# A change to a kernel

A Trainium2 kernel in Tile for eight cores. Each change is traced through the code before it is run; then its result is given, and at the end why.

## The inputs

From the reference program:

~~~python
kernel_name = 'mk_xattn_ffn_d1_seqx_r8_b92c80'
~~~

The reference program's inputs, by name, type and shape, before any split over the cores:

~~~text
x: bfloat16 [64, 64, 256]
ctx_2048: bfloat16 [64, 64, 256]
L0_xattn_Wq: bfloat16 [256, 256]
L0_xattn_Wk: bfloat16 [64, 256]
L0_xattn_Wv: bfloat16 [64, 256]
L0_xattn_Wfc: bfloat16 [256, 256]
L0_xattn_bfc: bfloat16 [256]
L0_ffn_gate_w: bfloat16 [8, 256]
L0_ffn_w1: bfloat16 [8, 256, 352]
L0_ffn_w2: bfloat16 [8, 176, 256]
L0_ffn_sw1: bfloat16 [176, 256]
L0_ffn_sw2: bfloat16 [176, 256]
L0_ffn_sw3: bfloat16 [256, 176]
~~~

## The kernel

This version passes the check below. Lines that stand in the diff are not repeated here, as marked.

~~~python
# ... lines 1 to 6 stand in the diff
F32 = mybir.dt.float32
BF16 = mybir.dt.bfloat16
U32 = mybir.dt.uint32
ALU = mybir.AluOpType
ACT = mybir.ActivationFunctionType
AX = mybir.AxisListType
ENG = mybir.EngineType
EPS = 1e-5
def input_shard_spec():
    sh = (("core_a", "core_b", "hbm"), None, None)
    return {"x": sh, "ctx_2048": sh}
def kernel(tc, ins, outs):
    nc = tc.nc
    out = outs[0]
    V, S, T, G = nc.vector, nc.scalar, nc.tensor, nc.gpsimd
    p = np.arange(128)
    f32c = np.zeros((128, 16), np.float32)
# ... lines 24 to 30 stand in the diff
        wp = es.enter_context(tc.tile_pool(name="wp", bufs=1))
        ap_ = es.enter_context(tc.tile_pool(name="ap", bufs=1))
        hp_ = es.enter_context(tc.tile_pool(name="hp", bufs=2))
        ps = es.enter_context(tc.tile_pool(name="ps", bufs=1, space=bass.MemoryType.PSUM))
        def bs(name, shape=(128, 512), dt=F32):
            return ps.tile(list(shape), dt, name=name, tag="s", bufs=6)
        def bm(name, shape=(128, 512), dt=F32):
            return ps.tile(list(shape), dt, name=name, tag="m", bufs=2)
        recv = [ap_.tile([128, 8, 256], BF16, name=f"recv{c}") for c in range(4)]
        xs = ap_.tile([128, 4, 256], BF16, name="xs")
        cs = ap_.tile([128, 4, 256], BF16, name="cs")
        ident = cp.tile([128, 128], BF16, name="ident")
        fc = cp.tile([128, 16], F32, name="fc")
        wq = wp.tile([128, 2, 256], BF16, name="wq")
        wkv = wp.tile([128, 256], BF16, name="wkv")
        wfc = wp.tile([128, 2, 256], BF16, name="wfc")
        bfc = cp.tile([128, 256], BF16, name="bfc")
        gw = wp.tile([8, 256], BF16, name="gw")
        swa = wp.tile([128, 2, 256], BF16, name="swa")
        swb = wp.tile([112, 256], BF16, name="swb")
        sw3 = wp.tile([128, 2, 176], BF16, name="sw3")
        w1 = wp.tile([128, 8, 2, 352], BF16, name="w1")
        w2 = wp.tile([128, 11, 256], BF16, name="w2")
        w1p = wp.tile([128, 2, 2, 11, 8, 16], BF16, name="w1p")
# ... lines 55 to 99 stand in the diff
            rs2 = ap_.tile([128, 4], F32, name="rs2")
            def stats(c0, c1, src, mv, rs):
                for c in range(c0, c1):
                    st = hp_.tile([128, 6], F32, name="st")
                    V.bn_stats(out=st[:], in_=src[:, c, :])
                    V.bn_aggr(out=mv[:, c, :], in_=st[:])
                ve = hp_.tile([128, c1 - c0], F32, name="ve")
                V.tensor_scalar_add(ve[:], mv[:, c0:c1, 1], EPS)
                G.tensor_tensor(out=rs[:, c0:c1], in0=ve[:], in1=nhalf[:, 0:c1 - c0], op=ALU.pow)
            def norm(c, src, dst, mv, rs):
                V.tensor_scalar(out=dst[:, c, :], in0=src[:, c, :], scalar1=mv[:, c, 0:1], scalar2=rs[:, c:c + 1],
                                op0=ALU.subtract, op1=ALU.mult)
            ctxT = ap_.tile([128, 2, 512], BF16, name="ctxT")
            kT = ap_.tile([128, 2, 512], BF16, name="kT")
            km = ap_.tile([128, 2, 8, 4, 64], BF16, name="km")
            xn = ap_.tile([128, 4, 256], BF16, name="xn")
            xnT = ap_.tile([128, 2, 512], BF16, name="xnT")
            xT = ap_.tile([128, 2, 512], BF16, name="xT")
            qT = ap_.tile([128, 2, 512], BF16, name="qT")
            wkT = wp.tile([128, 2, 8, 4, 8], BF16, name="wkT")
            wvT = wp.tile([128, 2, 64], BF16, name="wvT")
            wqT = wp.tile([128, 2, 256], BF16, name="wqT")
            def transp(pt, src, c0, c1):
                for c in range(c0, c1):
                    for k in range(2):
                        T.transpose(pt[:, k, (c - c0) * 128:(c - c0 + 1) * 128],
                                    src[:, c, k * 128:(k + 1) * 128], ident[:])
            def ctx_t(c0, c1):
                n = (c1 - c0) * 128
                pt = bs("pctx", (128, 2, n), BF16)
                transp(pt, cs, c0, c1)
                S.copy(ctxT[:, :, c0 * 128:c1 * 128], pt[:])
            def kproj(c0, c1):
                n = (c1 - c0) * 128
                sl = slice(c0 * 128, c1 * 128)
                pk = bs("pk", (128, 2, n))
                for t in range(2):
                    for k in range(2):
# ... lines 138 to 160 stand in the diff
                transp(pt, xn, c0, c1)
                V.tensor_copy(xnT[:, :, c0 * 128:c1 * 128], pt[:])
            def qproj(c0, c1):
                n = (c1 - c0) * 128
                sl = slice(c0 * 128, c1 * 128)
                pq = bs("pq", (128, 2, n))
                for t in range(2):
                    for k in range(2):
                        T.matmul(pq[:, t, :], lhsT=wqT[:, k, t * 128:(t + 1) * 128], rhs=xnT[:, k, sl],
                                 start=(k == 0), stop=(k == 1))
                S.copy(qT[:, :, sl], pq[:])
            def x_t(c0, c1, eng):
                n = (c1 - c0) * 128
                pt = bm("pxT", (128, 2, n), BF16)
                transp(pt, xs, c0, c1)
                eng(xT[:, :, c0 * 128:c1 * 128], pt[:])
            isq = 1.0 / float(np.sqrt(8.0))
            PT = ap_.tile([128, 4, 4, 2, 2, 2, 64], BF16, name="PT")
            rec = ap_.tile([128, 4, 32], F32, name="rec")
            x2 = ap_.tile([128, 4, 256], F32, name="x2")
            x2n = ap_.tile([128, 4, 256], BF16, name="x2n")
            x2nT = ap_.tile([128, 2, 512], BF16, name="x2nT")
            tl = ap_.tile([128, 4, 8], F32, name="tl")
            wfcT = wp.tile([128, 2, 256], BF16, name="wfcT")
            gT = wp.tile([128, 2, 8], BF16, name="gT")
            bfcT = wp.tile([128, 2, 128], BF16, name="bfcT")
            gwh = wp.tile([128, 2, 8], BF16, name="gwh")
            gwl = wp.tile([128, 2, 8], BF16, name="gwl")
            sgn = wp.tile([128, 8], F32, name="sgn")
            sc = {}
            def scores(units):
                for u in units:
                    sc[u] = bs("sc", (128, 2, 2, 2, 64))
                for t in range(2):
                    for jh in range(2):
                        for b in range(2):
                            for u in units:
                                c, r = divmod(u, 4)
                                tok = c * 128 + b * 64
                                T.matmul(sc[u][:, t, jh, b, :],
                                         lhsT=km[32 * r:32 * r + 32, t, 2 * c + b, 2 * jh:2 * jh + 2, :].rearrange("p j q -> p (j q)"),
                                         rhs=qT[32 * r:32 * r + 32, t, tok:tok + 64], start=True, stop=True)
            def exps(units):
                for u in units:
                    c, r = divmod(u, 4)
                    S.activation(PT[:, c, r].rearrange("p t jh b q -> p (t jh b q)"),
                                 sc[u][:].rearrange("p t jh b q -> p (t jh b q)"), ACT.Exp, scale=isq)
            st_ = {}
            def pvs(c):
                po = bm("po", (128, 8, 2, 2, 9))
                for g in range(8):
                    for jh in range(2):
                        for b in range(2):
                            T.matmul(po[64 * b:64 * b + 64, g, jh], lhsT=PT[:, c, g % 4, g // 4, jh, b, :],
                                     rhs=vbd[:, 2 * c + b, g], start=True, stop=True)
                pov = po[:].rearrange("p g jh jp e -> p (g jh jp) e")
                V.reciprocal(rec[:, c, :], pov[:, :, 8])
                ao = hp_.tile([128, 32, 8], BF16, name="ao")
# ... lines 219 to 249 stand in the diff
                eng(x2nT[:, :, c * 128:(c + 1) * 128], p2[:])
            mx = ap_.tile([128, 4, 8], F32, name="mx")
            ix = ap_.tile([128, 4, 8], U32, name="ix")
            dd = ap_.tile([128, 4, 8], F32, name="dd")
            th = ap_.tile([128, 4, 8], F32, name="th")
            ee = ap_.tile([128, 4, 8], F32, name="ee")
            zz = ap_.tile([128, 4], F32, name="zz")
            tt = ap_.tile([128, 4], F32, name="tt")
            ixf = ap_.tile([128, 4, 2], F32, name="ixf")
            oh = ap_.tile([128, 2, 4, 8], F32, name="oh")
            cw = ap_.tile([128, 4, 8], F32, name="cw")
            cwx = ap_.tile([128, 4, 8, 16], BF16, name="cwx")
            cwb = ap_.tile([128, 512], BF16, name="cwb")
            def router1(c0, c1):
                n = c1 - c0
                cl = slice(c0, c1)
                for c in range(c0, c1):
                    V.max(mx[:, c, :], tl[:, c, :])
                    V.max_index(ix[:, c, :], mx[:, c, :], tl[:, c, :])
                V.tensor_tensor(out=dd[:, cl], in0=mx[:, cl], in1=mx[:, cl, 0:1].broadcast_to([128, n, 8]),
                                op=ALU.subtract)
                V.tensor_tensor(out=dd[:, cl], in0=dd[:, cl], in1=rs2[:, cl].unsqueeze(2).broadcast_to([128, n, 8]),
                                op=ALU.mult)
                S.activation(th[:, cl], dd[:, cl], ACT.Tanh, scale=0.5)
                V.tensor_copy(ixf[:, cl], ix[:, cl, 0:2])
                for k in range(2):
                    V.tensor_tensor(out=oh[:, k, cl], in0=ixf[:, cl, k:k + 1].broadcast_to([128, n, 8]),
                                    in1=fc[:, 4:12].unsqueeze(1).broadcast_to([128, n, 8]), op=ALU.is_equal)
            def router2(c0, c1):
                n = c1 - c0
                cl = slice(c0, c1)
                V.tensor_scalar(out=ee[:, cl], in0=th[:, cl], scalar1=-1.0, scalar2=1.0, op0=ALU.mult, op1=ALU.add)
                V.reciprocal(ee[:, cl], ee[:, cl])
                V.scalar_tensor_tensor(out=ee[:, cl], in0=th[:, cl], scalar=1.0, in1=ee[:, cl],
                                       op0=ALU.add, op1=ALU.mult)
                V.tensor_reduce(zz[:, cl], ee[:, cl], axis=AX.X, op=ALU.add)
                V.tensor_tensor(out=tt[:, cl], in0=ee[:, cl, 0], in1=ee[:, cl, 1], op=ALU.add)
                V.scalar_tensor_tensor(out=tt[:, cl], in0=zz[:, cl], scalar=1e-20, in1=tt[:, cl],
                                       op0=ALU.mult, op1=ALU.add)
                V.reciprocal(tt[:, cl], tt[:, cl])
                for k in range(2):
                    V.tensor_tensor(out=oh[:, k, cl], in0=oh[:, k, cl], in1=ee[:, cl, k:k + 1].broadcast_to([128, n, 8]),
                                    op=ALU.mult)
                V.tensor_tensor(out=cw[:, cl], in0=oh[:, 0, cl], in1=oh[:, 1, cl], op=ALU.add)
                for c in range(c0, c1):
                    V.tensor_scalar_mul(cwx[:, c], cw[:, c].unsqueeze(2).broadcast_to([128, 8, 16]), tt[:, c:c + 1])
                pcw = bm("pcw", (128, n * 128), BF16)
# ... lines 297 to 307 stand in the diff
                        l = w1p[:, k, w, t].rearrange("p e i -> p (e i)")
                    else:
                        l = swaT[:, w, k, :]
                    T.matmul(dst, lhsT=l, rhs=x2nT[:, k, sl], start=(k == 0), stop=(k == 1))
            def up(ts, c0, c1, pool_mul):
                n = (c1 - c0) * 128
                nt = len(ts)
                sl = slice(c0 * 128, c1 * 128)
                gu = bs("gu", (128, 2, nt, n))
                if ts == [12]:
                    for k in range(2):
                        T.matmul(gu[0:112, 0, 0, :], lhsT=swbT[:, k, :], rhs=x2nT[:, k, sl], start=(k == 0), stop=(k == 1))
                    sg = hp_.tile([128, nt, n], BF16, name="sg", bufs=4)
                    S.activation(sg[0:48], gu[0:48, 0], ACT.Silu)
                    V.tensor_tensor(out=hT[0:48, 12, sl], in0=sg[0:48, 0], in1=gu[64:112, 0, 0], op=ALU.mult)
                    return
                for w in range(2):
                    for i, t in enumerate(ts):
                        up_mm(gu[:, w, i, :], t, w, sl)
                sg = hp_.tile([128, nt, n], BF16, name="sg", bufs=4)
                S.activation(sg[:], gu[:, 0], ACT.Silu)
                if ts[0] >= 11:
                    V.tensor_tensor(out=hT[:, ts[0], sl].unsqueeze(1), in0=sg[:], in1=gu[:, 1], op=ALU.mult)
                    return
                hu = hp_.tile([128, nt, n], BF16, name="hu", bufs=4)
                V.tensor_tensor(out=hu[:], in0=sg[:], in1=gu[:, 1], op=ALU.mult)
                eng = G if pool_mul else V
                eng.tensor_tensor(out=hT[:, ts[0]:ts[0] + nt, sl], in0=hu[:],
                                  in1=cwb[:, sl].unsqueeze(1).broadcast_to([128, nt, n]), op=ALU.mult)
            def down(py, ci, c, t, first, last):
                sl = slice(c * 128, (c + 1) * 128)
                r = w2[:, t, :] if t < 11 else (sw3aT[:] if t == 11 else sw3bT[:])
                T.matmul(py[:, ci, :], lhsT=hT[:, t, sl], rhs=r, start=first, stop=last)
            ov = out.rearrange("(r c b) s d -> c (b s) r d", r=8, c=4)
            def send(py, ci, c):
                V.tensor_tensor(out=recv[c][:, 0, :], in0=py[:, ci, :], in1=x2[:, c, :], op=ALU.add)
                for arm in tc.SwitchCoreId([ENG.Pool, ENG.SP], n=256):
                    rank = arm.logical % 8
                    if rank == 0:
                        if c == 0:
                            cc.wait_entry_barrier(synchronizes=[r[:] for r in recv])
                        cc.wait_inc(cc.sems[c], inc_total(arm), acquire=[recv[c][:]])
                        nc.sync.dma_start(out=ov[c], in_=recv[c][:])
                    else:
                        dst = PhysicalAddress.from_phys(
                            logical_to_physical_core_id(arm.logical - rank, arm.node_id_4), node_id=arm.node_id_4)
                        cc.remote_dma(recv[c][:, rank, :], recv[c][:, 0, :], remote_sem=cc.sems[c],
                                      pid=dst.pnc, routing_id=dst.rid,
# ... lines 356 to 364 stand in the diff
            for k in range(2):
                T.transpose(pkv[:, k, :], wkv[:, k * 128:(k + 1) * 128], ident[:])
# ... lines 367 to 527 stand in the diff
    d = logical_to_physical_core_id(base, arm.node_id_4)
    n = 0
    for r in range(1, 8):
        s = logical_to_physical_core_id(base + r, arm.node_id_4)
        n += bin(get_dma_mask_from_physical(s, d)).count("1")
    return n
~~~

## The check

Each version is built for the chip and then run in the instruction-level simulator with its race detector on. The run must end, and the outputs must be finite and agree with the reference within bounds. A version can fail by a data race, a semaphore race, a deadlock, NaN or inf, wrong values, a read of memory that it has not written, or a refusal by the build. The simulator fills memory that was never written with NaN and refuses most reads of bytes that still belong to an earlier tile. Tile gives a tile its slot at its first write; tiles of one tag take their slots in the order in which the code first writes them, while other ready work may be reordered; a deadlock over slots is found when the kernel is built.

## Change 1, to the kernel above

~~~diff
--- before.py
+++ after.py
@@ -1,6 +1,5 @@
 import contextlib
 import numpy as np
-import ml_dtypes
 import concourse.bass as bass
 from concourse import mybir
 from concourse.libnrt import logical_to_physical_core_id, PhysicalAddress, get_dma_mask_from_physical
@@ -24,7 +23,6 @@
     for j in range(4):
         f32c[:, j] = ((p % 32) // 8 == j)
     f32c[:, 4:12] = np.arange(8)[None, :]
-    ident_d = nc.inline_tensor(np.eye(128, dtype=ml_dtypes.bfloat16), "ident_c")
     f32c_d = nc.inline_tensor(f32c, "f32_c")
     with contextlib.ExitStack() as es:
         cp = es.enter_context(tc.tile_pool(name="cp", bufs=1))
@@ -55,45 +53,51 @@
         xv = ins["x"].rearrange("(c b) s d -> (b s) c d", b=2)
         cv = ins["ctx_2048"].rearrange("(c b) s d -> (b s) c d", b=2)
         es.enter_context(tc.manual_schedule(engines={ENG.PE, ENG.Activation, ENG.DVE, ENG.Pool, ENG.SP}))
+        def w1_load(e):
+            nc.sync.dma_start(out=w1[:, e:e + 2].rearrange("p e k n -> p (e k) n"),
+                              in_=ins["L0_ffn_w1"][e:e + 2].rearrange("e (k p) n -> p (e k) n", p=128))
         nc.sync.dma_start(out=xs[:, 0, :], in_=xv[:, 0, :])
-        nc.scalar.dma_start(out=ident[:], in_=ident_d[:, :])
         nc.scalar.dma_start(out=cs[:, 0, :], in_=cv[:, 0, :])
-        nc.sync.dma_start(out=wkv[0:64, :], in_=ins["L0_xattn_Wk"][:, :])
-        nc.sync.dma_start(out=wkv[64:128, :], in_=ins["L0_xattn_Wv"][:, :])
-        nc.scalar.dma_start(out=wq[:], in_=ins["L0_xattn_Wq"].rearrange("(t p) i -> p t i", p=128))
+        S.preload_act_table(ACT.Exp)
         nc.sync.dma_start(out=xs[:, 1, :], in_=xv[:, 1, :])
+        nc.scalar.dma_start(out=wkv[0:64, :], in_=ins["L0_xattn_Wk"][:, :])
+        nc.scalar.dma_start(out=wkv[64:128, :], in_=ins["L0_xattn_Wv"][:, :])
+        nc.sync.dma_start(out=wq[:], in_=ins["L0_xattn_Wq"].rearrange("(t p) i -> p t i", p=128))
         nc.scalar.dma_start(out=cs[:, 1, :], in_=cv[:, 1, :])
         nc.sync.dma_start(out=xs[:, 2:4, :], in_=xv[:, 2:4, :])
         nc.sync.dma_start(out=cs[:, 2:4, :], in_=cv[:, 2:4, :])
         nc.sync.dma_start(out=wfc[:], in_=ins["L0_xattn_Wfc"].rearrange("(t p) i -> p t i", p=128))
-        S.preload_act_table(ACT.Exp)
-        nc.gpsimd.dma_start(out=fc[:], in_=f32c_d[:, :])
-        nc.gpsimd.dma_start(out=gw[:], in_=ins["L0_ffn_gate_w"][:, :])
-        nc.gpsimd.dma_start(out=bfc[:], in_=ins["L0_xattn_bfc"][:].unsqueeze(0).broadcast_to([128, 256]))
+        nc.sync.dma_start(out=bfc[:], in_=ins["L0_xattn_bfc"][:].unsqueeze(0).broadcast_to([128, 256]))
         for e in range(0, 8, 2):
-            nc.sync.dma_start(out=w1[:, e:e + 2].rearrange("p e k n -> p (e k) n"),
-                              in_=ins["L0_ffn_w1"][e:e + 2].rearrange("e (k p) n -> p (e k) n", p=128))
-        nc.sync.dma_start(out=w2[:].rearrange("p t h -> p (t h)"),
-                          in_=ins["L0_ffn_w2"].rearrange("e (i t) h -> (e i) (t h)", t=11))
+            w1_load(e)
+        nc.sync.dma_start(out=gw[:], in_=ins["L0_ffn_gate_w"][:, :])
+        for e in range(8):
+            nc.sync.dma_start(out=w2[16 * e:16 * e + 16], in_=ins["L0_ffn_w2"][e].rearrange("(t i) h -> i t h", i=16))
         nc.sync.dma_start(out=swa[:, 0, :], in_=ins["L0_ffn_sw1"][0:128, :])
         nc.sync.dma_start(out=swa[:, 1, :], in_=ins["L0_ffn_sw2"][0:128, :])
         nc.sync.dma_start(out=sw3[:], in_=ins["L0_ffn_sw3"].rearrange("(t p) i -> p t i", p=128))
         nhalf = cp.tile([128, 4], F32, name="nhalf")
         avg = cp.tile([128, 128], BF16, name="avg")
         nones = cp.tile([128, 128], BF16, name="nones")
+        vbd = ap_.tile([128, 8, 8, 2, 9], BF16, name="vbd")
+        hT = ap_.tile([128, 13, 512], BF16, name="hT")
+        sw3bT = wp.tile([128, 256], BF16, name="sw3bT")
         G.memset(nhalf[:], -0.5)
-        vbd = ap_.tile([128, 8, 8, 2, 9], BF16, name="vbd")
-        G.memset(vbd[:], 0.0)
+        G.memset(ident[:], 0.0)
+        G.affine_select(out=ident[:], in_=ident[:], pattern=[[-1, 128]], base=0, channel_multiplier=1,
+                        compare_op=ALU.not_equal, fill=1.0)
+        nc.gpsimd.dma_start(out=fc[:], in_=f32c_d[:, :])
+        V.memset(vbd[:], 0.0)
         for jp in range(2):
-            G.memset(vbd[64 * jp:64 * jp + 64, :, :, jp, 8:9], 1.0)
-        G.memset(avg[:], 1.0 / 128)
-        G.memset(nones[:], -1.0)
-        G.memset(swb[:], 0.0)
-        nc.gpsimd.dma_start(out=swb[0:48, :], in_=ins["L0_ffn_sw1"][128:176, :])
-        nc.gpsimd.dma_start(out=swb[64:112, :], in_=ins["L0_ffn_sw2"][128:176, :])
-        with tc.collective(
-            replica_groups=[list(range(8))], shared_outs=[r[:] for r in recv], sems=4
-        ) as cc:
+            V.memset(vbd[64 * jp:64 * jp + 64, :, :, jp, 8:9], 1.0)
+        V.memset(avg[:], 1.0 / 128)
+        V.memset(nones[:], -1.0)
+        V.memset(swb[:], 0.0)
+        V.memset(hT[:, 12, :], 0.0)
+        V.memset(sw3bT[:], 0.0)
+        nc.sync.dma_start(out=swb[0:48, :], in_=ins["L0_ffn_sw1"][128:176, :])
+        nc.sync.dma_start(out=swb[64:112, :], in_=ins["L0_ffn_sw2"][128:176, :])
+        if True:
             mv1 = ap_.tile([128, 4, 2], F32, name="mv1")
             mv2 = ap_.tile([128, 4, 2], F32, name="mv2")
             rs1 = ap_.tile([128, 4], F32, name="rs1")
@@ -138,23 +142,23 @@
                         T.matmul(pk[:, t, :], lhsT=wkT[:, k, 4 * t:4 * t + 4].rearrange("p a b c -> p (a b c)"),
                                  rhs=ctxT[:, k, sl], start=(k == 0), stop=(k == 1))
                 S.copy(kT[:, :, sl], pk[:])
+            def kmask(c0, c1):
+                sl = slice(c0 * 128, c1 * 128)
                 nb = 2 * (c1 - c0)
-                for t in range(2):
-                    for j in range(4):
-                        V.tensor_scalar_mul(km[:, t, 2 * c0:2 * c1, j, :],
-                                            kT[:, t, sl].rearrange("p (b q) -> p b q", b=nb), fc[:, j:j + 1])
+                for j in range(4):
+                    V.tensor_scalar_mul(km[:, :, 2 * c0:2 * c1, j, :],
+                                        kT[:, :, sl].rearrange("p t (b q) -> p t b q", b=nb), fc[:, j:j + 1])
             def vproj(c0, c1):
-                nb = 2 * (c1 - c0)
-                pv = bs("pv", (128, nb, 64))
-                for b in range(nb):
-                    tok = c0 * 128 + b * 64
+                pv = bs("pv", (128, c1 - c0, 64))
+                for c in range(c0, c1):
+                    for k in range(2):
+                        T.matmul(pv[:, c - c0, :], lhsT=ctxT[:, k, c * 128:(c + 1) * 128],
+                                 rhs=wvT[:, k, :], start=(k == 0), stop=(k == 1))
+                vv = vbd[:].rearrange("p (c b) g jp e -> p c b g jp e", b=2)
+                for b in range(2):
                     for jp in range(2):
-                        for k in range(2):
-                            T.matmul(pv[64 * jp:64 * jp + 64, b, :], lhsT=ctxT[:, k, tok:tok + 64],
-                                     rhs=wvT[:, k, :], start=(k == 0), stop=(k == 1))
-                for jp in range(2):
-                    V.tensor_copy(vbd[64 * jp:64 * jp + 64, 2 * c0:2 * c1, :, jp, 0:8],
-                                  pv[64 * jp:64 * jp + 64].rearrange("p b (g d) -> p b g d", g=8))
+                        V.tensor_copy(vv[64 * jp:64 * jp + 64, c0:c1, b, :, jp, 0:8],
+                                      pv[64 * b:64 * b + 64].rearrange("p c (g d) -> p c g d", g=8))
             def xn_t(c0, c1):
                 n = (c1 - c0) * 128
                 pt = bs("pxn", (128, 2, n), BF16)
@@ -219,31 +223,38 @@
                 V.tensor_tensor(out=ao[:], in0=pov[:, :, 0:8],
                                 in1=rec[:, c, :].unsqueeze(2).broadcast_to([128, 32, 8]), op=ALU.mult)
                 st_[c] = ao
-            def tail1(c, eng):
+            aTs = ap_.tile([128, 4, 2, 128], BF16, name="aTs")
+            def tail_a(c, eng):
                 ao = st_[c]
                 pa = bm("pa", (128, 2, 128), BF16)
                 for k in range(2):
                     T.transpose(pa[:, k, :], ao[:, 16 * k:16 * k + 16].rearrange("p a d -> p (a d)"), ident[:])
-                aT = hp_.tile([128, 2, 128], BF16, name="aT")
-                eng(aT[:], pa[:])
-                px = bm("px", (128, 264))
-                T.matmul(px[:, 0:256], lhsT=avg[:], rhs=bfc[:], start=True, stop=False)
-                for k in range(2):
-                    T.matmul(px[:, 0:256], lhsT=aT[:, k, :], rhs=wfcT[:, k, :], start=False, stop=(k == 1))
-                sl = slice(c * 128, (c + 1) * 128)
-                for k in range(2):
-                    T.matmul(px[:, 256:264], lhsT=xT[:, k, sl], rhs=gT[:, k, :], start=(k == 0), stop=False)
-                for k in range(2):
-                    T.matmul(px[:, 256:264], lhsT=bfcT[:, k, :], rhs=gT[:, k, :], start=False, stop=False)
-                for k in range(2):
-                    T.matmul(px[:, 256:264], lhsT=aT[:, k, :], rhs=gwl[:, k, :], start=False, stop=False)
-                for k in range(2):
-                    T.matmul(px[:, 256:264], lhsT=aT[:, k, :], rhs=gwh[:, k, :], start=False, stop=(k == 1))
-                V.tensor_tensor(out=x2[:, c, :], in0=px[:, 0:256], in1=xs[:, c, :], op=ALU.add)
+                eng(aTs[:, c], pa[:])
+            def tail_b(c):
+                px = bm("px", (128, 256))
+                T.matmul(px[:], lhsT=avg[:], rhs=bfc[:], start=True, stop=False)
+                for k in range(2):
+                    T.matmul(px[:], lhsT=aTs[:, c, k, :], rhs=wfcT[:, k, :], start=False, stop=(k == 1))
+                V.tensor_tensor(out=x2[:, c, :], in0=px[:], in1=xs[:, c, :], op=ALU.add)
                 stats(c, c + 1, x2, mv2, rs2)
-                V.scalar_tensor_tensor(out=tl[:, c, :], in0=sgn[:], scalar=mv2[:, c, 0:1], in1=px[:, 256:264],
-                                       op0=ALU.mult, op1=ALU.add)
+            def tail_c(c):
                 norm(c, x2, x2n, mv2, rs2)
+            def logits(c0, c1):
+                pl = bm("pl", (128, 2, 8))
+                for c in range(c0, c1):
+                    sl = slice(c * 128, (c + 1) * 128)
+                    o = pl[:, c - c0, :]
+                    for k in range(2):
+                        T.matmul(o, lhsT=xT[:, k, sl], rhs=gT[:, k, :], start=(k == 0), stop=False)
+                    for k in range(2):
+                        T.matmul(o, lhsT=bfcT[:, k, :], rhs=gT[:, k, :], start=False, stop=False)
+                    for k in range(2):
+                        T.matmul(o, lhsT=aTs[:, c, k, :], rhs=gwl[:, k, :], start=False, stop=False)
+                    for k in range(2):
+                        T.matmul(o, lhsT=aTs[:, c, k, :], rhs=gwh[:, k, :], start=False, stop=(k == 1))
+                for c in range(c0, c1):
+                    V.scalar_tensor_tensor(out=tl[:, c, :], in0=sgn[:], scalar=mv2[:, c, 0:1], in1=pl[:, c - c0, :],
+                                           op0=ALU.mult, op1=ALU.add)
             def tail2(c, eng):
                 p2 = bm("p2", (128, 2, 128), BF16)
                 transp(p2, x2n, c, c + 1)
@@ -297,11 +308,9 @@
                 for c in range(c0, c1):
                     T.transpose(pcw[:, (c - c0) * 128:(c - c0 + 1) * 128], cwx[:, c].rearrange("p e i -> p (e i)"), ident[:])
                 S.copy(cwb[:, c0 * 128:c1 * 128], pcw[:])
-            hT = ap_.tile([128, 13, 512], BF16, name="hT")
             swaT = wp.tile([128, 2, 2, 128], BF16, name="swaT")
             swbT = wp.tile([128, 2, 112], BF16, name="swbT")
             sw3aT = wp.tile([128, 256], BF16, name="sw3aT")
-            sw3bT = wp.tile([128, 256], BF16, name="sw3bT")
             def up_mm(dst, t, w, sl):
                 for k in range(2):
                     if t < 11:
@@ -356,9 +365,32 @@
                                       dma_engine_mask=get_dma_mask_from_physical(arm.pa.phys, dst.phys))
             def w1_perm(e, k):
                 G.tensor_copy(w1p[:, k, :, :, e, :],
-                              w1[:, e, k, :].rearrange("p (w i t) -> p w t i", w=2, t=11))
-            G.memset(hT[:, 12, :], 0.0)
-            G.memset(sw3bT[:], 0.0)
+                              w1[:, e, k, :].rearrange("p (w t i) -> p w t i", w=2, t=11))
+            def gate_weights():
+                pg = bm("pg", (128, 2, 8 + 128), BF16)
+                for k in range(2):
+                    T.transpose(pg[:, k, 0:8], gw[:, k * 128:(k + 1) * 128], ident[0:8, 0:8])
+                for k in range(2):
+                    T.transpose(pg[:, k, 8:136], bfc[:, k * 128:(k + 1) * 128], ident[:])
+                V.tensor_copy(gT[:], pg[:, :, 0:8])
+                V.tensor_copy(bfcT[:], pg[:, :, 8:136])
+            def gate_fold():
+                pgw = bm("pgw", (128, 3, 8))
+                for k in range(2):
+                    for o in range(2):
+                        T.matmul(pgw[:, k, :], lhsT=wfc[:, o, k * 128:(k + 1) * 128], rhs=gT[:, o, :],
+                                 start=(o == 0), stop=(o == 1))
+                for k in range(2):
+                    T.matmul(pgw[:, 2, :], lhsT=nones[:], rhs=gT[:, k, :], start=(k == 0), stop=(k == 1))
+                V.tensor_copy(gwh[:], pgw[:, 0:2, :])
+                V.tensor_copy(sgn[:], pgw[:, 2, :])
+                V.tensor_tensor(out=gwl[:], in0=pgw[:, 0:2, :], in1=gwh[:], op=ALU.subtract)
+            def wT4(dst, src, name, eng):
+                pt = bs(name, (128, 2, 256), BF16)
+                for o in range(2):
+                    for k in range(2):
+                        T.transpose(pt[:, k, o * 128:(o + 1) * 128], src[:, o, k * 128:(k + 1) * 128], ident[:])
+                eng(dst, pt[:])
             pkv = bm("pkv", (128, 2, 128), BF16)
             stats(0, 1, xs, mv1, rs1)
             ctx_t(0, 1)
@@ -367,161 +399,149 @@
             for k in range(2):
                 V.tensor_copy(wkT[:, k], pkv[:, k, 0:64].rearrange("p (g d) -> p g d", g=8)
                               .unsqueeze(2).broadcast_to([128, 8, 4, 8]))
+            stats(1, 2, xs, mv1, rs1)
+            wT4(wqT[:], wq, "pwq", S.copy)
+            kproj(0, 1)
             norm(0, xs, xn, mv1, rs1)
-            pwq = bm("pwq", (128, 2, 256), BF16)
-            for o in range(2):
-                for k in range(2):
-                    T.transpose(pwq[:, k, o * 128:(o + 1) * 128], wq[:, o, k * 128:(k + 1) * 128], ident[:])
-            S.copy(wqT[:], pwq[:])
             xn_t(0, 1)
-            kproj(0, 1)
             qproj(0, 1)
-            V.tensor_copy(wvT[:], pkv[:, :, 64:128])
-            scores([0, 1, 2, 3])
-            stats(1, 2, xs, mv1, rs1)
+            kmask(0, 1)
             ctx_t(1, 2)
             norm(1, xs, xn, mv1, rs1)
+            scores([0, 1, 2, 3])
             xn_t(1, 2)
             kproj(1, 2)
+            exps([0])
             qproj(1, 2)
-            exps([0, 1])
-            vproj(0, 1)
+            exps([1])
+            kmask(1, 2)
+            V.tensor_copy(wvT[:], pkv[:, :, 64:128])
             scores([4, 5])
-            exps([2, 3])
             stats(2, 4, xs, mv1, rs1)
             ctx_t(2, 4)
+            exps([2, 3])
+            vproj(0, 2)
+            wT4(wfcT[:], wfc, "pwf", S.copy)
             norm(2, xs, xn, mv1, rs1)
             norm(3, xs, xn, mv1, rs1)
-            w1_perm(0, 0)
-            w1_perm(0, 1)
-            pwf = bm("pwf", (128, 2, 256), BF16)
-            for o in range(2):
-                for k in range(2):
-                    T.transpose(pwf[:, k, o * 128:(o + 1) * 128], wfc[:, o, k * 128:(k + 1) * 128], ident[:])
-            V.tensor_copy(wfcT[:], pwf[:])
-            x_t(0, 2, V.tensor_copy)
-            pg = bm("pg", (128, 2, 8 + 128), BF16)
-            for k in range(2):
-                T.transpose(pg[:, k, 0:8], gw[:, k * 128:(k + 1) * 128], ident[0:8, 0:8])
-            for k in range(2):
-                T.transpose(pg[:, k, 8:136], bfc[:, k * 128:(k + 1) * 128], ident[:])
-            V.tensor_copy(gT[:], pg[:, :, 0:8])
-            V.tensor_copy(bfcT[:], pg[:, :, 8:136])
-            pgw = bm("pgw", (128, 3, 8))
-            for k in range(2):
-                for o in range(2):
-                    T.matmul(pgw[:, k, :], lhsT=wfc[:, o, k * 128:(k + 1) * 128], rhs=gT[:, o, :],
-                             start=(o == 0), stop=(o == 1))
-            for k in range(2):
-                T.matmul(pgw[:, 2, :], lhsT=nones[:], rhs=gT[:, k, :], start=(k == 0), stop=(k == 1))
-            V.tensor_copy(gwh[:], pgw[:, 0:2, :])
-            V.tensor_tensor(out=gwl[:], in0=pgw[:, 0:2, :], in1=gwh[:], op=ALU.subtract)
-            V.tensor_copy(sgn[:], pgw[:, 2, :])
             xn_t(2, 4)
+            kproj(2, 4)
             exps([4])
-            kproj(2, 4)
             qproj(2, 4)
             exps([5])
             pvs(0)
-            vproj(1, 2)
-            scores([6, 7, 8, 9])
+            kmask(2, 4)
+            scores([6, 7])
+            tail_a(0, V.tensor_copy)
             exps([6, 7])
-            tail1(0, V.tensor_copy)
+            scores([8, 9])
+            tail_b(0)
+            scores([10, 11])
+            exps([8])
             pvs(1)
-            for e in (0, 1):
-                for k in range(2):
-                    if e:
-                        w1_perm(e, k)
+            tail_c(0)
+            exps([9])
+            scores([12, 13])
+            tail_a(1, V.tensor_copy)
             vproj(2, 4)
-            exps([8, 9])
-            scores([10, 11, 12, 13])
-            tail1(1, V.tensor_copy)
-            for e in (2, 3):
+            tail2(0, V.tensor_copy)
+            exps([10, 11])
+            tail_b(1)
+            cc = es.enter_context(tc.collective(
+                replica_groups=[list(range(8))], shared_outs=[r[:] for r in recv], sems=4))
+            for e in range(8):
                 for k in range(2):
                     w1_perm(e, k)
-            tail2(0, S.copy)
-            exps([10, 11])
-            pvs(2)
+            scores([14, 15])
+            gate_weights()
+            tail_c(1)
+            tail2(1, V.tensor_copy)
+            x_t(0, 2, V.tensor_copy)
+            exps([12, 13])
+            gate_fold()
+            exps([14, 15])
+            S.preload_act_table(ACT.Silu)
+            logits(0, 2)
             router1(0, 2)
-            scores([14, 15])
-            tail2(1, S.copy)
-            exps([12, 13, 14, 15])
-            S.preload_act_table(ACT.Silu)
-            router2(0, 2)
-            for e in (4, 5, 6, 7):
-                for k in range(2):
-                    w1_perm(e, k)
             A = (0, 2)
             up([0], *A, True)
-            x_t(2, 4, S.copy)
+            router2(0, 2)
             up([1], *A, True)
+            pvs(2)
+            up([2], *A, True)
+            up([3], *A, True)
+            tail_a(2, S.copy)
+            up([4], *A, True)
             pvs(3)
-            up([2], *A, True)
-            tail1(2, S.copy)
-            up([3], *A, True)
-            up([4], *A, True)
+            tail_b(2)
+            up([5], *A, True)
+            up([6], *A, True)
+            tail_c(2)
+            tail_a(3, S.copy)
+            up([7], *A, True)
+            tail_b(3)
             tail2(2, S.copy)
-            up([5], *A, True)
-            tail1(3, S.copy)
+            up([8], *A, True)
             pw1 = bm("pw1", (128, 512), BF16)
             for w in range(2):
                 for k in range(2):
                     T.transpose(pw1[:, w * 256 + k * 128:w * 256 + k * 128 + 128], swa[:, w, k * 128:(k + 1) * 128], ident[:])
             S.copy(swaT[:].rearrange("p w k o -> p (w k o)"), pw1[:])
-            up([6], *A, True)
+            tail_c(3)
+            up([9], *A, True)
             tail2(3, S.copy)
             pw2 = bm("pw2", (128, 2, 112), BF16)
             for k in range(2):
                 T.transpose(pw2[:, k, :], swb[:, k * 128:(k + 1) * 128], ident[0:112, 0:112])
             S.copy(swbT[:], pw2[:])
-            up([7], *A, True)
-            router1(2, 4)
+            up([10], *A, False)
+            x_t(2, 4, S.copy)
             pw3 = bm("pw3", (128, 2, 256), BF16)
             for t in range(2):
                 T.transpose(pw3[:, 0, t * 128:(t + 1) * 128], sw3[:, t, 0:128], ident[:])
                 T.transpose(pw3[0:48, 1, t * 128:(t + 1) * 128], sw3[:, t, 128:176], ident[:])
             S.copy(sw3aT[:], pw3[:, 0, :])
             S.copy(sw3bT[0:48], pw3[0:48, 1, :])
-            up([8], *A, True)
-            router2(2, 4)
-            up([9], *A, False)
-            up([10], *A, False)
             up([11], *A, False)
+            logits(2, 4)
             up([12], *A, False)
+            router1(2, 4)
             pyA = bm("pyA", (128, 2, 256))
             order = list(range(13))
             B = (2, 3)
             C = (3, 4)
-            pairs = [[0, 1], [2, 3], [4, 5], [6, 7], [8, 9], [10], [11], [12]]
+            pairs = [[11], [12], [0, 1], [2, 3], [4, 5], [6, 7], [8, 9], [10]]
             dn = [(ci, t) for ci in range(2) for t in order]
             di = 0
-            for i, pr in enumerate(pairs):
-                up(pr, *B, i in (0, 2))
-                for _ in range(4):
-                    if di < len(dn):
-                        ci, t = dn[di]
+            def down_a(n):
+                nonlocal_di[0] += 0
+                for _ in range(n):
+                    if nonlocal_di[0] < len(dn):
+                        ci, t = dn[nonlocal_di[0]]
                         down(pyA, ci, ci, t, t == 0, t == 12)
                         if t == 12:
                             send(pyA, ci, ci)
-                        di += 1
-            while di < len(dn):
-                ci, t = dn[di]
-                down(pyA, ci, ci, t, t == 0, t == 12)
-                if t == 12:
-                    send(pyA, ci, ci)
-                di += 1
+                        nonlocal_di[0] += 1
+            nonlocal_di = [0]
+            for i, pr in enumerate(pairs):
+                up(pr, *B, i in (2, 4))
+                if i == 0:
+                    router2(2, 4)
+                down_a(4)
+            down_a(26)
             pyB = bm("pyB", (128, 1, 256))
-            dn = order[:]
+            od = [11, 12] + list(range(11))
+            dn2 = od[:]
             for i, pr in enumerate(pairs):
-                up(pr, *C, i in (0, 2))
+                up(pr, *C, i in (2, 4))
                 for _ in range(2):
-                    if dn:
-                        t = dn.pop(0)
-                        down(pyB, 0, 2, t, t == 0, t == 12)
+                    if dn2:
+                        t = dn2.pop(0)
+                        down(pyB, 0, 2, t, t == od[0], t == od[-1])
             send(pyB, 0, 2)
             pyC = bm("pyC", (128, 1, 256))
-            for t in order:
-                down(pyC, 0, 3, t, t == 0, t == 12)
+            for t in od:
+                down(pyC, 0, 3, t, t == od[0], t == od[-1])
             send(pyC, 0, 3)
 def inc_total(arm):
     base = arm.logical - arm.logical % 8
~~~

### Trace

**Step 1. Hunks in order.**
- Imports and `ident_d`: `ml_dtypes` and the inline identity go.
- Loads: DMA queues are reshuffled. `w2` is loaded per expert with `"(t i) h -> i t h"`. `ident` is built on Pool with `memset` and `affine_select`. The `vbd`, `avg`, `nones`, `swb`, `hT[:, 12]` and `sw3bT` memsets move to V. The `with tc.collective` becomes `if True:`.
- `kproj`/`kmask`/`vproj`: masking is split off. `pv` is now [128, chunks, 64], tokens on partitions.
- `tail1` is split into `tail_a`, `tail_b`, `tail_c` and `logits`. New tile `aTs`, new PSUM tile `pl` (tag m).
- `hT` and `sw3bT` declarations move up.
- `w1_perm` rearrange changes. New helpers `gate_weights`, `gate_fold`, `wT4` (tag s).
- Main schedule: every call is reordered. The collective is entered through `es`. The order of down accumulation changes for chunks 2 and 3.

**Step 2. Identity.** `G.memset(ident[:], 0.0)`, then `affine_select` with `base=0, channel_multiplier=1, pattern=[[-1, 128]]` evaluates p - j. At p=0, j=0 the value is 0, `not_equal` is false, and 1.0 is filled. At p=5, j=4 it is 1 and the zero stays. At p=127, j=127 it is 0 again and gives 1.0. Both operands are in SBUF, and each partition reads only itself. The first transpose, in `ctx_t(0, 1)`, comes later in the code. Closed by the `fill=1.0` line.

**Step 3. Do the new hidden orders of w1 and w2 agree?** `w1` has 352 = 2·11·16 columns. `"p (w t i) -> p w t i"` puts hidden 16t+i of expert e at `w1p[:, k, w, t, e, i]`, so output partition 16e+i of block t holds hidden 16t+i. `w2[16 * e:16 * e + 16]` takes row 16t+i to partition 16e+i, block t. First: e=0, t=0, i=0 gives row 0 on both sides. Last: e=7, t=10, i=15 gives row 175, partition 127. Both sides match.

**Step 4. vproj.** For `vproj(0, 2)`, `pv[:, c - c0, :]` is 128 tokens by 64, two k matmuls per chunk. The start for c=1 comes after c=0 has stopped, so clearing the bank's written bits loses no partial sum; the Trainium skill's PSUM page says that only bits, not data, are cleared. The copy takes partitions 64b..64b+63 to 64jp..64jp+63; for b=1, jp=0 it goes from 64 to 0. The destination shape is [64, 2, 8, 8] and the source `"p c (g d)"` is [64, 2, 8, 8]. There is one tensor input, in PSUM. `wvT` is copied just above, and `vbd` is zeroed earlier. `pvs` then reads batch 2c+b with keys on 64jp+q, as placed. Closed.

**Step 5. kmask.** `km[:, :, 2 * c0:2 * c1, j, :]` is [128, 2, nb, 64], as is the rearranged `kT`. `kmask(0, 1)` precedes scores 0-3, `kmask(1, 2)` precedes 4-7, `kmask(2, 4)` precedes 8-15. All closed.

**Step 6. PSUM slots, tag s, six.** Could `scores([4, 5])` stall, given that `exps([2, 3])` follows the `ctx_t(2, 4)` copy on Activation? At that point `sc` 2 and 3 are held; 0 and 1 are released by exps already issued, and `pxn`, `pk`, `pq` have earlier readers. `sc` 4, 5 and `pctx` make five. Strict rotation would put score 5 on score 2's slot and close a cycle. The earlier code's `pk` of `kproj(1, 2)`, however, was the eleventh tile and would likewise have needed score 0's slot before its exp, and that code builds. Slots therefore come from those that are free. Later, before `exps([10, 11])`: scores 10-13 and `pv`, five. Before `exps([12, 13])`: scores 12-15, four. No cycle.

**Step 7. PSUM slots, tag m, two.** `pkv` is last read by the `wvT` copy, before any other m tile. Then `po`, `pa`, `px`, `po`, `pa`, `p2`, `px`, `pg`, `p2`, `pxT`, `pgw`, `pl`, `pcw` are each consumed by a copy or arithmetic that follows directly. `pyA` is first written in `down_a(4)`, after `pcw` of `router2(2, 4)`. No hold on two slots waits for a third.

**Step 8. tail and logits.** `tail_a` writes `aTs[:, c]` before `tail_b(c)`. `logits(0, 2)` needs `gT`, `bfcT`, `gwh`, `gwl`, `sgn`, `xT` 0:256, `mv2`: `gate_weights()`, `x_t(0, 2, ...)`, `gate_fold()` and `tail_b(0)`, `tail_b(1)` all stand above it. `sgn` and `gwh` are written before use. The two `pl` groups run one after the other. Closed for chunks 0-1. For chunks 2-3, `x_t(2, 4, S.copy)` and `tail_b(3)` precede `logits(2, 4)`.

**Step 9. Experts in pass A: who writes `cwb` before it is read?** The calls are now:
`router1(0, 2)`, `A = (0, 2)`, `up([0], *A, True)`, `router2(0, 2)`, `up([1], *A, True)`.
In `up`, with ts=[0], neither early return applies (`ts == [12]`, `ts[0] >= 11`). With n=256 and nt=1 it reaches `eng.tensor_tensor(out=hT[:, 0:1, 0:256], in0=hu[:], in1=cwb[:, sl]...)`, with `eng = G` because `pool_mul` is True. The read covers `cwb[:, 0:256]`.

The writer of `cwb` is `S.copy(cwb[:, c0 * 128:c1 * 128], pcw[:])`, inside `router2`. Could a prior call or memset fill it? `router2(0, 2)` comes one line later; `router2(2, 4)` is in the pass B loop and fills 256:512. The memsets cover `nhalf`, `ident`, `vbd`, `avg`, `nones`, `swb`, `hT[:, 12]`, `sw3bT`, not `cwb`. The removed schedule had `router2(0, 2)` before `up([0], *A, True)`.

Could Tile's tracking delay the read until after the write? Dependencies are taken from the order in which the code issues the accesses. The later copy is a write after this read, so it must wait for the read. The schedule is also manual for PE, Activation, DVE, Pool and SP. The read therefore precedes every write of `cwb`, which has not even been given a slot by a first write. This does not close.

**Step 10. Same question for the rest.** `up([1])` to `up([10])` of pass A follow `router2(0, 2)`. In pass B the first pair `[11]` skips `cwb`, and `router2(2, 4)` comes at i == 0 before pair `[12]` and `[0, 1]`. Only the first call is misplaced.

**Step 11. Down accumulation and collective.** `down_a` covers 26 entries, t 0 to 12 for ci 0 and then ci 1, start at t=0 and stop at t=12. For `od`, start is t=11 and stop t=10, its first and last, with hT 11 and 12 of chunk 2 written by the first two pairs; the [11] call precedes its down. The eight trips consume 13 entries, two at a time, ending within the seventh. The collective enters before any `send`, and `es` unwinds it before the pools, as the nesting did. `send`'s waits are untouched.

**Step 12. Weighing.** Layout, masks, slots and groups hold. One fault is certain on every schedule: expert block 0 of pass A multiplies by `cwb[:, 0:256]` before anything writes it. The multiply touches unwritten memory before any output is formed, so the forecast is a read of never-written memory; if it passed unnoticed, NaN in `hT[:, 0]` would reach the outputs.

Verdict before the run: it reads memory that it has not written, or goes out of bounds (chance of passing: 4 in 100).

### Result

The version read memory that it had not written, or went out of bounds.

~~~text
concourse.bass_interp.WorkerFailure: Worker process crashed during simulation: 1 (exit code 1), 2 (exit code 1), 3 (exit code 1), 4 (exit code 1), 5 (exit code 1), 6 (exit code 1), 7 (exit code 1), 8 (exit code 1)
Worker 1 raised RuntimeError: Attempt to read data for sbuf tensor cwb_218 (id: 69) accessed memory that's uninitialized
(The other workers' errors are in this exception's `raised`, and on stderr.)
~~~

## Trying a fix

Step 9 found this fault: worker 1's uninitialized read of `cwb_218` is the Pool multiply of `up([0], *A, True)`, issued before `router2(0, 2)` writes `cwb[:, 0:256]`. The repair must put that writer first; swapping the two calls does so and keeps the remaining order.

~~~diff
--- before.py
+++ after.py
@@ -465,6 +465,6 @@
             router1(0, 2)
             A = (0, 2)
+            router2(0, 2)
             up([0], *A, True)
-            router2(0, 2)
             up([1], *A, True)
             pvs(2)
~~~

`S.copy` now fills `cwb[:, 0:256]` before the first multiply, which waits for it. `pcw` still follows `pl` in tag m, `pl` has its readers above, and `gu` still finds a free slot in tag s, so no slot cycle appears. In pass B `router2(2, 4)` already precedes every reader of the other half. The remaining risk is a second fault hidden behind the stop, in the reordered tail, the collective or the sends. Chance of passing: 86 in 100.

The patched version passed the check.

The run confirms the swap: the whole check passes, collective and sends included, though the patched version was not run on a chip. The patch cures the fault, since the multiply now takes the router weights. It gives up the early issue of block 0's matmuls and Silu ahead of `router2(0, 2)`, one detail of the new schedule. No second place needs mending: `router2(2, 4)` already stands above the readers of its columns.

## Why change 1 failed

Tile takes dependencies in code order, so a write issued later can never feed a read issued earlier; the later write waits for the read instead. That rule comes from how Tile tracks accesses, and the simulator's refusal agrees with it. Before the change, the earlier place of `router2(0, 2)` in the schedule protected these columns.

A chip would be harmed too: block 0 of chunks 0 and 1 would be scaled by whatever SBUF held instead of the router weights, and `down` would add it into the output. Not run.

The trace in hindsight. Step 9 decided it, and both runs bear it out: the unpatched version stopped at that read, and the patched version, with only the two calls swapped, passed.

Step 6: in the earlier code `pk` of `kproj(1, 2)` is the eleventh tile of tag s, as the step says: `pctx`, `pxn`, `pk`, `pq`, four `sc`, `pctx` and `pxn` come before it, while `pkv` and `pwq` are tag m there. Its conclusion about free slots is an inference about the builder; the patched version's build met no deadlock.

Step 1 says of the main schedule that "every call is reordered", which is too wide: the diff keeps `stats(0, 1, xs, mv1, rs1)` and `ctx_t(0, 1)` at its head as unchanged lines. Nothing in the verdict rests on it.

To carry over. When a schedule is reordered by moving helper calls, list for each moved call the tiles its body reads, closures included, and check that the helper which first writes those columns is called earlier.
